# A change to a kernel

A Trainium2 kernel in raw Bass. Each change is traced through the code before it is run; then its result is given, and at the end why.

## The inputs

From the reference program:

~~~python
kernel_name = 'mk_seq_postln_d2_jaxref_r8_927d2f'
~~~

The reference program's inputs, by name, type and shape:

~~~text
L0_attn_x: float32 [4, 512, 256]
L0_attn_wq: float32 [256, 2048]
L0_attn_w_down: float32 [256, 128]
L0_attn_w_up: float32 [128, 4096]
L0_attn_wo: float32 [2048, 256]
L0_ffn_W_router: float32 [256, 8]
L0_ffn_W_gate: float32 [256, 688]
L0_ffn_W_up: float32 [256, 688]
L0_ffn_W_down: float32 [688, 256]
L0_ffn_sA_gate: float32 [256, 8]
L0_ffn_sB_gate: float32 [8, 688]
L0_ffn_sA_up: float32 [256, 8]
L0_ffn_sB_up: float32 [8, 688]
L0_ffn_sA_down: float32 [688, 8]
L0_ffn_sB_down: float32 [8, 256]
L0_ffn_A_gate: float32 [8, 256, 8]
L0_ffn_B_gate: float32 [8, 8, 688]
L0_ffn_A_up: float32 [8, 256, 8]
L0_ffn_B_up: float32 [8, 8, 688]
L0_ffn_A_down: float32 [8, 688, 8]
L0_ffn_B_down: float32 [8, 8, 256]
L0_ffn_expert_bias: float32 [8]
L1_attn_Wq: float32 [256, 2048]
L1_attn_Wk: float32 [256, 2048]
L1_attn_Wv: float32 [256, 2048]
L1_attn_Wo: float32 [2048, 256]
L1_attn_bo: float32 [256]
L1_ffn_gate_w: float32 [64, 256]
L1_ffn_w_gate: float32 [64, 256, 176]
L1_ffn_w_up: float32 [64, 256, 176]
L1_ffn_w_down: float32 [64, 176, 256]
L1_ffn_sw_gate: float32 [256, 352]
L1_ffn_sw_up: float32 [256, 352]
L1_ffn_sw_down: float32 [352, 256]
~~~

## The kernel

This version passes the check below. Parts that the changes do not touch are left out, as marked.

~~~python
from contextlib import ExitStack
import numpy as np
import concourse.bass as bass
from concourse import mybir
ALU = mybir.AluOpType
ACT = mybir.ActivationFunctionType
AX_X = mybir.AxisListType.X
F32 = mybir.dt.float32
F32R = mybir.dt.float32r
BF16 = mybir.dt.bfloat16
U32 = mybir.dt.uint32
P = 128
BATCH, T, D = 4, 512, 256
# ... lines 14 to 17 left out
HEADS, DH = 16, 128
PAIRS = HEADS // 2
STEPS = 2 * BATCH
# ... lines 21 to 43 left out
def program(nc, io, out):
    ctx = ExitStack()
    with ctx:
# ... lines 47 to 51 left out
        ps = ctx.enter_context(nc.psum_tensor("ps", [P, 8, 512], F32))
        BS, BA, BW, BO = 0, 2, 4, 7
        def place(name, kb, shape, dt=F32):
            with ExitStack() as stack:
                if kb:
                    stack.enter_context(nc.sbuf_tensor(name + "_below", [P, int(kb * 256)], F32))
                return stack.enter_context(nc.sbuf_tensor(name, shape, dt))
# ... lines 59 to 67 left out
        causal = place("causal", 74, [P, T], BF16)
        c_end = place("c_end", 170, [P, BATCH, DH])
        rope = place("rope_sb", 76, [P, 2, T])
        wq_in = place("wq_in", 80, [P, KD, 2 * DH])
        wk_in = place("wk_in", 82, [P, 2 * DH])
        wq = [place(f"wq{h}", 83 + 2 * h, [P, KD, 2 * DH], F32R) for h in range(2)]
        wk = [place(f"wk{h}", 87 + h, [P, 2 * DH], F32R) for h in range(2)]
        U = place("U", 89, [P, HEADS, D])
        U_low = place("U_low", 89, [P, HEADS, D], F32R)
        U_high = place("U_high", 174, [P, HEADS, D], F32R)
        qT = place("qT", 105, [P, 2, BATCH, T])
        kT = place("kT", 121, [P, 2, BATCH, T])
        prod = [[place(f"prod{i}{j}", 137 + 8 * i + 4 * j, [P, 2, T]) for j in range(2)] for i in range(2)]
        nm = place("nm", 153.25, [P, 2, TPB])
        rs = place("rs", 153.5, [P, 2, TPB])
        rinv = place("rinv", 153.75, [P, 2, TPB])
        wd_in = place("wd_in", 154, [P, KD, DH])
        wd = [place(f"wd{h}", 155 + h, [P, KD, DH], F32R) for h in range(2)]
        wv = place("wv", 157, [P, HEADS, DH])
        wvT = place("wvT", 191, [P, HEADS, DH])
        wo = place("wo", 174, [P, HEADS, D])
        identr = place("identr", 207, [P, P], F32R)
        probs = [place(f"probs{i}", 154 + 5 * i, [P, 10 * P]) for i in range(2)]
        pT = place("pT", 164, [P, TPB - 1, T], F32R)
        pT_low = place("pT_low", 191, [P, TPB - 1, T], F32R)
# ... lines 93 to 99 stand in the diff
        la_in = place("la_in", 143, [P, KD, NA])
        dn_low = place("dn_low", 191, [M0, FT0, D + NL], F32R)
        dn_high = [place(f"dn_high{j}", at, [M0, FT0 // 2, D + NL], F32R) for j, at in enumerate((198.6875, 150))]
        ldn = place("ldn", 140, [NL, D])
        gu = [place(f"gu{h}", 20 + 11 * h, [P, KD, 2, F0], F32R) for h in range(2)]
        lb = [place(f"lb{h}", 42 + 5.5 * h, [NL, 2, F0], F32R) for h in range(2)]
        la = [place(f"la{h}", 53 + 1.25 * h, [P, KD, NA], F32R) for h in range(2)]
        x1T = [[place(f"x1T{i}{h}", at + 4 * h, [P, KD, T], F32R) for h in range(2)] for i, at in enumerate((60, 102))]
        xaT = [place(f"xaT{h}", 56 + 12 * h, [NL, 2, T], F32R) for h in range(2)]
        gated = [place(f"gated{h}", 72 + 2 * h, [M0, T]) for h in range(2)]
        hidT = place("hidT", 76, [M0, FT0, T])
        hid_low = place("hid_low", 76, [M0, FT0, T], F32R)
        hid_high = [place(f"hid_high{j}", at, [M0, 2, T], F32R) for j, at in enumerate((170, 186, 154))]
        haT = place("haT", 88, [NL, T])
        xa = place("xa", 90, [P, TPB, 2 * NL])
        ha = place("ha", 92.5, [P, TPB, NL])
        x1s = place("x1s", 94, [P, TPB, D])
        stat = place("stat", 19.25, [P, TPB, 6])
        meanvar = place("meanvar", 19.375, [P, TPB, 2])
        vareps = place("vareps", 19.5, [P, TPB])
        rstd = place("rstd", 19.625, [P, TPB])
        sig = place("sig", 99, [P, TPB, E0])
        biased = place("biased", 99.25, [P, TPB, E0])
        top8 = place("top8", 99.5, [P, TPB, 8])
        topi = place("topi", 99.75, [P, TPB, 8], U32)
# ... lines 125 to 222 left out
        olo_ready, olo_first = x_turned, KD * BATCH
# ... lines 224 to 227 left out
        proj_ready, products_ready, roped = sem("proj_ready"), sem("products_ready"), sem("roped")
# ... lines 229 to 231 left out
        transposed, pt_copied, pv_done, ot_copied = sem("transposed"), sem("pt_copied"), sem("pv_done"), sem("ot_copied")
        uhi_ready, uhi_first = u_copied, HEADS // 2
        ulo_ready, ulo_first = c_turned, BATCH
# ... lines 235 to 252 left out
        sums_loaded_first = (16, 32, 16 * PAIRS, 16 * PAIRS)
# ... lines 254 to 287 left out
        hidhi_ready, hidhi_first = pt_copied, 4 * STEPS * PAIRS
        hidlo_ready, hidlo_first = ptlo_ready, 3 * STEPS * PAIRS
        x2_ready, x2hi_ready, x2lo_ready = sem("x2_ready"), sem("x2hi_ready"), sem("x2lo_ready")
        LOOK = 4
        PROJECTIONS = STEPS * PAIRS
# ... lines 293 to 326 left out
        def _(sp):
# ... lines 328 to 339 left out
            with sp.Fori(1, PAIRS) as g:
                load_pair(g)
            sp.wait_ge(out_ready, 2 * STEPS * (PAIRS - 2))
# ... lines 343 to 367 left out
            sp.wait_ge(roped, 4 * STEPS * PAIRS)
            load_small()
            sp.dma_start(bo_sb[:], io["L1_attn_bo"].rearrange("(a e) -> a e", a=1).broadcast_to([P, D])).then_inc(dn_loaded, 16)
            sp.wait_ge(acc_added, 4 * STEPS * PAIRS)
# ... lines 372 to 452 left out
        def _(pool):
            nc.gpsimd.memset(ident[:], 0.0).then_inc(zeroed, 1)
            nc.gpsimd.memset(causal[:], 0.0).then_inc(zeroed, 1)
            nc.gpsimd.memset(ones[:], 1.0).then_inc(consts_ready, 1)
            nc.gpsimd.memset(halfp[:], -0.5).then_inc(consts_ready, 1)
            nc.gpsimd.iota(iota8[:], pattern=[[1, 64]], base=0, channel_multiplier=0,
                           allow_small_or_imprecise_dtypes=True).then_inc(consts_ready, 1)
            pool.wait_ge(zeroed, 2)
            nc.gpsimd.affine_select(out=ident[:], in_=ident[:], compare_op=ALU.not_equal, fill=1.0, base=0,
                                    pattern=[[-1, P]], channel_multiplier=1).then_inc(consts_ready, 1)
            nc.gpsimd.affine_select(out=causal[:, T - P:T], in_=causal[:, T - P:T], compare_op=ALU.is_ge, fill=MASKED, base=0,
                                    pattern=[[-1, P]], channel_multiplier=1).then_inc(consts_ready, 1)
            def rotate(dst, b, idx, parity, scores_before):
                pool.wait_ge(products_ready, 2 * idx + 2)
                if scores_before is not None:
                    pool.wait_ge(scores_ready, scores_before)
                byc, bys = prod[parity]
                for h in range(2):
                    r = slice(64 * h, 64 * h + 64)
                    nc.gpsimd.tensor_tensor(dst[0:64, h, b, :], byc[r, 0, :], bys[r, 1, :],
                                            ALU.subtract).then_inc(roped, 1)
                    nc.gpsimd.tensor_tensor(dst[64:128, h, b, :], bys[r, 0, :], byc[r, 1, :],
                                            ALU.add).then_inc(roped, 1)
            def root(n):
                pool.wait_ge(var_ready, n)
                nc.gpsimd.tensor_tensor(rstd[:], vareps[:], halfp[:], ALU.pow).then_inc(rstd_ready, 1)
            def u_rest(j, turned):
                pool.wait_ge(roped, 4 * turned)
# ... lines 481 to 490 stand in the diff
                    pool.wait_ge(ulo_ready, ulo_first + 1)
                rotate((qT, kT)[idx % 2], idx // 2, idx, idx % 2, None)
            def pair(g, first, last):
                for n in range(STEPS - LOOK if last else STEPS):
                    b = (n + LOOK) // 2 % BATCH
                    if last and n == 2:
                        pool.wait_ge(roped, 4 * (g * STEPS + LOOK + n))
                        root(1)
                        pool.wait_ge(rstd_ready, 1)
# ... lines 500 to 510 stand in the diff
            pair(PAIRS - 1, False, True)
            def x2_rest(b):
                pool.wait_ge(x2hi_ready, b + 1)
                t = slice(b * TPB, b * TPB + TPB)
                nc.gpsimd.memset(x2[0][:, t, D - 1:D].bitcast(F32), 1.0).then_inc(x2_ones, 1)
# ... lines 516 to 523 stand in the diff
            x2_rest(0)
            pool.wait_ge(acc_added, 4 * STEPS * PAIRS)
            pool3_done = [0, 0]
            def halve(whole, hi, lo, ready, between=None):
                one = ones[0:whole.shape[0], :]
                if len(whole.shape) == 3:
                    one = one.rearrange("p (a n) -> p a n", a=1)
                nc.gpsimd.tensor_tensor(hi, whole, one.broadcast_to(list(whole.shape)), ALU.mult).then_inc(pool3, 1)
                pool3_done[1] += 1
                if between:
                    between()
                pool.wait_ge(pool3, pool3_done[0] + pool3_done[1])
                nc.gpsimd.tensor_tensor(lo, whole, hi.bitcast(F32), ALU.subtract).then_inc(ready, 1)
            def halve_wq3(p):
                j = slice(p * P, (p + 1) * P)
                halve(wq3_in[:, :, j], wq3[0][:, :, j], wq3[1][:, :, j], wq3_ready)
            def halve_wo3(p):
                halve(wo3_in[:, p, :], wo3[0][:, p, :], wo3[1][:, p, :], wo3_ready)
            def halve_wk3(c, between=None):
                pool.wait_ge(wk3_loaded, 16 * c + 16)
                if isinstance(c, int) and c == 0:
                    o = [w[:] for w in wk3_first]
                else:
                    o = [w[:, bass.ds(c - 1, 1), :, :].rearrange("p c k n -> p (c k) n") for w in wk3_later]
                halve(wk3_in[:], o[0], o[1], wk3_ready, between)
            def centre_wv3(c):
                pool.wait_ge(wv3_loaded, 32 * c + 32)
                nc.gpsimd.tensor_tensor(wv3[:], wv3_in[:], wv_end[:].rearrange("p (a n) -> p a n", a=1).broadcast_to([P, KD, CH]),
                                        ALU.subtract).then_inc(wv3_ready, 1)
# ... lines 553 to 582 left out
            def chunk3(c, first, last):
                for b in range(BATCH):
                    n = c * BATCH + b
                    for i in range(TPB):
# ... lines 587 to 590 left out
                        if not (first and b == 0 and i == 0):
# ... lines 592 to 663 left out
        def _(act):
            def copy(o, i):
                return nc.scalar.activation(o, i, ACT.Copy)
# ... lines 667 to 669 left out
            def split_wk(g):
                act.wait_ge(wk_loaded, 16 * g + 16)
                copy(wk[0][:], wk_in[:]).then_inc(wk_hi, 1)
            def x_halves(b):
                for k in range(KD):
                    act.wait_ge(x_turned, 2 * b + k + 1)
                    copy(xT[0][:, k, b * T:(b + 1) * T], ps[:, 2 * b + k, :]).then_inc(xhi_ready, 1)
            def c_halves(b):
                act.wait_ge(c_ready, b + 1)
                copy(cT[0][:, b * T:(b + 1) * T], ps[:, b, :]).then_inc(chi_ready, 1)
            def u_high(j):
                act.wait_ge(u_copied, 8 + j)
                copy(U_high[:, 2 * j:2 * j + 2, :], U[:, 2 * j:2 * j + 2, :]).then_inc(uhi_ready, 1)
            nc.scalar.dma_start(wd_in[:], io["L0_attn_w_down"].rearrange("(k p) n -> p k n", p=P)).then_inc(wd_loaded, 16)
            act.wait_ge(consts_ready, 5)
            copy(identr[:], ident[:]).then_inc(consts_ready, 1)
            x_halves(0)
            act.wait_ge(wd_loaded, 16)
            copy(wd[0][:], wd_in[:]).then_inc(wd_hi, 1)
# ... lines 689 to 696 left out
            for b in range(BATCH):
                act.wait_ge(c_turned, b + 1)
                copy(c_tok[0][:, b, :, :], ps[:, 4 + b, 0:(TPB - 1) * P].rearrange("p (i l) -> p i l", i=TPB - 1))
                copy(c_end[:, b, :], ps[:, 4 + b, (TPB - 1) * P:T]).then_inc(ctok_ready, 1)
            for j in range(4):
                act.wait_ge(wv_turned, j + 1)
                copy(wvT[:, 4 * j:4 * j + 4, :], ps[:, (0, 1, 4, 5)[j], :].rearrange("p (i l) -> p i l", i=4)).then_inc(wvT_ready, 1)
            for j in range(8):
                act.wait_ge(u_ready, j + 1)
                copy(U[:, 2 * j:2 * j + 2, :], ps[:, (6, 7, 0, 1, 4, 5, 6, 7)[j], :].rearrange("p (i l) -> p i l", i=2)).then_inc(u_copied, 1)
            u_high(0)
            def ffn_weights_halves(n):
                if n == 4:
                    act.wait_ge(gu_loaded, 32)
                    act.wait_ge(proj_ready, PROJECTIONS)
                if n == 5:
                    act.wait_ge(la_loaded, 8 * 16)
                if n == 6:
                    act.wait_ge(lb_loaded, 64)
                for m in w0_hi_at[n]:
                    halves, whole = w0_pieces[m]
                    copy(halves[0], whole).then_inc(w0_hi, 1)
            def x1_halves(b):
                for k in range(KD):
                    act.wait_ge(x1_turned, b * KD + (k + 1))
                    copy(x1T[b % 2][0][:, k, :], ps[:, x1_bank(b) + k, :]).then_inc(x1hi_ready, 1)
            def step(g, n, first, last):
                s = g * STEPS + n
                start = first and n == 0
                hh = n % 2
                def exps(i):
                    act.wait_ge(negmax_ready, 4 * s + i + 1)
                    if not (first and n < 2) and i == 0:
                        act.wait_ge(transposed, 3 * s - 3)
                    off = P * (i * (i + 1) // 2)
                    nc.scalar.activation(probs[hh][:, off:off + (i + 1) * P], ps[:, BS + i % 2, 0:(i + 1) * P], ACT.Exp,
                                         bias=nm[:, hh, i:i + 1], scale=-1.0,
                                         accum_out=rs[:, hh, i:i + 1]).then_inc(probs_ready, 1)
                exps(0)
                exps(1)
# ... lines 737 to 743 stand in the diff
                    act.wait_ge(proj_ready, s + LOOK)
                    split_wq(g + 1)
                if n == 4 and not last:
                    act.wait_ge(proj_ready, s + LOOK)
                    split_wk(g + 1)
                act.wait_ge(transposed, 3 * s + 1)
                if not start:
                    act.wait_ge(pv_done, s)
                copy(pT[:, 0, 0:2 * P], ps[:, BW + 2, 0:2 * P])
                copy(pT[:, 1, P:2 * P], ps[:, BW + 2, 2 * P:3 * P]).then_inc(pt_copied, 1)
                act.wait_ge(transposed, 3 * s + 2)
                copy(pT[:, :, 2 * P:3 * P], ps[:, BW, 0:3 * P].rearrange("p (k q) -> p k q", q=P)).then_inc(pt_copied, 1)
                act.wait_ge(transposed, 3 * s + 3)
                copy(pT[:, :, 3 * P:4 * P], ps[:, BW + 1, 0:3 * P].rearrange("p (k q) -> p k q", q=P)).then_inc(pt_copied, 1)
                copy(pT_end[:], ps[:, BW + 1, 3 * P:4 * P]).then_inc(pt_copied, 1)
                if first and n < HEADS // 2 - 1:
                    u_high(n + 1)
                if last and n == 6:
                    x1_halves(0)
                if last and n in w0_hi_at:
                    ffn_weights_halves(n)
            def pair(g, first, last):
                for n in range(STEPS):
                    step(g, n, first, last)
            pair(0, True, False)
            with act.Fori(1, PAIRS - 1) as g:
                pair(g, False, False)
            pair(PAIRS - 1, False, True)
# ... lines 772 to 779 left out
            def xa_halves(b):
                for w in range(2):
                    act.wait_ge(xa_turned, b * 2 + (w + 1))
                    copy(xaT[0][:, w, :], ps[0:NL, xa_bank(b) + w, :]).then_inc(xahi_ready, 1)
            def x2_halves(b, bank):
                for k in range(KD):
                    act.wait_ge(x2_turned, b * KD + (k + 1))
                    copy(x2T[b][0][:, k, :], ps[:, bank + k, :]).then_inc(x2Thi_ready, 1)
            def x2_rows(b):
                act.wait_ge(x2_ready, b * TPB + TPB)
                t = bass.ds(b * TPB, TPB)
                copy(x2[0][:, t, 0:D - 1], acc[:, t, 0:D - 1]).then_inc(x2hi_ready, 1)
            def dn_halves(j):
                act.wait_ge(dn_loaded, 13 * 16)
                if j:
                    act.wait_ge(acc_added, 4 * STEPS * PAIRS)
                if j == 0:
                    copy(dn_high[0][:], dn[:, 0:3, :]).then_inc(dn_hi, 1)
                else:
                    copy(dn_high[1][:, 0:1, :], dn[:, 3:4, :])
                    copy(dn_high[1][0:114, 1:3, :], dn[0:114, 4:6, :]).then_inc(dn_hi, 1)
            def ffn0(b, last):
                for m, (f, size) in enumerate(F0S):
                    act.wait_ge(gate_ready, b * FT0 + (m + 1))
                    if m >= 2:
                        act.wait_ge(hid_ready, b * FT0 + (m - 1))
                    nc.scalar.activation(gated[m % 2][0:size, :], ps[0:size, m % 2, :], ACT.Silu).then_inc(gated_ready, 1)
                    act.wait_ge(hid_ready, b * FT0 + (m + 1))
                    copy(hid_high[m // 2][0:size, m % 2, :], hidT[0:size, m, :]).then_inc(hidhi_ready, 1)
                    if b == 0 and m in (1, 2):
                        dn_halves(m - 1)
                    if m == 4 and not last:
                        x1_halves(b + 1)
                    if m == 3 and last:
                        x2_halves(0, 4)
                if not last:
                    scores0(b + 1)
                    xa_halves(b + 1)
                else:
                    x2_halves(1, 4)
                    x2_halves(2, 4)
                act.wait_ge(ha_turned, b + 1)
                copy(haT[:], ps[0:NL, 6, :]).then_inc(haT_ready, 1)
                if not last:
                    x2_rows(b)
# ... lines 825 to 831 stand in the diff
            def relu(o, i):
                return nc.scalar.activation(o, i, ACT.Relu)
            def keys(n, p, bank=1):
                act.wait_ge(k_ready, 4 * n + (p + 1))
                if p == 0 and not (isinstance(n, int) and n == 0):
                    act.wait_ge(g_ready, 2 * n)
                relu(k3[0][:, p, :], ps[:, bank, :]).then_inc(khi_ready, 1)
            def grams(n, half):
                for k in (1, 0):
                    act.wait_ge(g_ready, 2 * n + (2 - k))
                    if k == 1 and not (isinstance(n, int) and n == 0):
                        act.wait_ge(kv_ready, n)
                        act.wait_ge(ksb_ready, 16 * n)
                    copy(g3[:, k, :], ps[:, 2 + k, :]).then_inc(g_copied, 1)
                    if k == 1:
                        act.wait_ge(g_copied, 2 * n + 1)
                        nc.scalar.dma_start(ks_dram[half:half + 1, :], g3[P - 1:P, 1, :]).then_inc(ks_stored, 16)
            def turned(u):
                act.wait_ge(qt_ready, u + 1)
                if not (isinstance(u, int) and u == 0):
                    act.wait_ge(out3_ready, u)
                copy(qn3[0][:], ps[:, 4, :].rearrange("p (j t) -> p j t", j=PPC)).then_inc(qnhi_ready, 1)
            def x3_halves(b):
                for k in range(KD):
                    act.wait_ge(x3_turned, b * KD + (k + 1))
                    copy(x3T[b][0][:, k, :], ps[:, x3_bank(b, k), :]).then_inc(x3hi_ready, 1)
            def chunk3(c, first, last):
                for b in range(BATCH):
                    n = c * BATCH + b
                    for i in range(TPB):
                        u = c * (BATCH * TPB) + (b * TPB + i)
                        start = first and b == 0
# ... lines 864 to 871 left out
                        if i == 0:
# ... lines 873 to 875 left out
                            for h in range(2):
                                r = slice(64 * h, 64 * h + 64)
                                copy(kvT[0][r, :, r], ps[r, 2, :].rearrange("p (j e) -> p j e", j=PPC)[:, :, r]).then_inc(kvhi_ready, 1)
                        if i == 1:
                            for k in range(2):
# ... lines 881 to 883 left out
                                copy(kvo[0][:, 2 * k:2 * k + 2, :], ps[:, 3 + 2 * k, :].rearrange("p (j n) -> p j n", j=2)
                                     ).then_inc(kvohi_ready, 1)
                        if not (start and i == 0):
                            turned(u - 1)
# ... lines 888 to 891 left out
                        if i == 3 and last and b == 2:
                            act.wait_ge(sw_loaded, 5 * 16)
                            act.wait_ge(gw_turned, 1)
                            copy(gwT[0][:], ps[:, 5, 0:KD * E1].rearrange("p (k e) -> p k e", k=KD)).then_inc(sw_hi, 1)
                            act.wait_ge(q_ready, (BLOCKS - 1) * TPB)
                            copy(sw[0][:], sw_in[:]).then_inc(sw_hi, 1)
# ... lines 898 to 909 left out
            turned(BLOCKS * TPB - 1)
# ... lines 911 to 929 left out
            def shared_rows(b, h):
# ... lines 931 to 933 left out
                copy(o, ps[:, shared_bank(b, h), :].rearrange("p (i n) -> p i n", i=2)).then_inc(shared_done, 1)
# ... lines 935 to 954 left out
            def turned_rows(s):
# ... lines 956 to 958 left out
                copy(xsT[s % 2][:], ps[:, 0, 0:KD * P].rearrange("p (k n) -> p k n", k=KD)).then_inc(xsT_ready, 1)
# ... lines 960 to 977 left out
            for s in range(GROUPS):
                act.wait_ge(hE_turned, s + 1)
                copy(hET[:], ps[0:IH, 0, 0:2 * P].rearrange("p (k n) -> p k n", k=2)).then_inc(hET_ready, 1)
# ... lines 981 to 984 left out
                if s + 2 < GROUPS:
                    turned_rows(s + 2)
                if s in (1, 2, 3):
                    gate4(2, s - 1)
                if s in (4, 5):
                    shared_rows(2, s - 4)
                if s in (7, 8, 9):
                    gate4(3, s - 7)
                if s in (10, 11):
                    shared_rows(3, s - 10)
            outputs4(GROUPS - 1)
            for b in range(BATCH - 1):
                act.wait_ge(shift_ready, b + 1)
                for t in range(b * TPB, b * TPB + TPB):
                    nc.scalar.activation(fin[:, t, :], fin[:, t, :], ACT.Identity, bias=shift16[:, t:t + 1],
                                         scale=rstd16[:, t:t + 1]).then_inc(out_done, 1)
        @block.vector
        def _(dve):
            def rest(o, whole, hi):
                return nc.vector.tensor_tensor(o, whole, hi.bitcast(F32), ALU.subtract)
            def split_wq(g):
                dve.wait_ge(wq_hi, g + 1)
                nc.vector.scalar_tensor_tensor(out=wq[1][:], in0=wq_in[:], scalar=SCALE, in1=wq[0][:].bitcast(F32),
                                               op0=ALU.mult, op1=ALU.subtract).then_inc(wq_lo, 1)
# ... lines 1009 to 1019 stand in the diff
                for k in range(KD):
                    dve.wait_ge(xhi_ready, 2 * b + k + 1)
                    rest(xT[1][:, k, b * T:(b + 1) * T], ps[:, 2 * b + k, :],
                         xT[0][:, k, b * T:(b + 1) * T]).then_inc(xlo_ready, 1)
            def c_rests(b):
                dve.wait_ge(chi_ready, b + 1)
                rest(cT[1][:, b * T:(b + 1) * T], ps[:, b, :], cT[0][:, b * T:(b + 1) * T]).then_inc(clo_ready, 1)
            x_rests(0)
            dve.wait_ge(wd_hi, 1)
            rest(wd[1][:], wd_in[:], wd[0][:]).then_inc(wd_lo, 1)
            x_rests(1)
            x_rests(2)
            c_rests(0)
            x_rests(3)
            for b in range(1, BATCH):
                c_rests(b)
            split_wq(0)
            split_wk(0)
            for b in range(BATCH):
                dve.wait_ge(ctok_ready, b + 1)
                rest(c_tok[1][:, b, :, :], ps[:, 4 + b, 0:(TPB - 1) * P].rearrange("p (i l) -> p i l", i=TPB - 1),
                     c_tok[0][:, b, :, :]).then_inc(clo_ready, 1)
            dve.wait_ge(rope_loaded, 16)
            dve.wait_ge(consts_ready, 5)
            for idx in range(LOOK - 1):
                products(idx, idx % 2, idx < 2)
# ... lines 1046 to 1051 left out
            def settle_by_memset():
                settle()
                nc.vector.memset(scratch[:], 0.0)
            def tiles(b):
                return [acc[:, bass.ds(b * TPB + i, 1), :] for i in range(TPB)]
            def statistics(tiles, n):
                nc.vector.memset(scratch[:], 0.0)
                for i, a in enumerate(tiles):
                    link(nc.vector.bn_stats(stat[:, i, :], a))
                settle_by_memset()
                for i in range(len(tiles)):
                    link(nc.vector.bn_aggr(meanvar[:, i, :], stat[:, i, :]))
                settle()
                nc.vector.tensor_scalar(vareps[:], meanvar[:, :, 1], EPS, None, ALU.add).then_inc(var_ready, 1)
                if n is not None:
                    dve.wait_ge(rstd_ready, n)
            def step(g, n, first, last):
                s = g * STEPS + n
                hh = n % 2
                def top(i):
                    dve.wait_ge(scores_ready, 4 * s + i + 1)
                    dve.sem_inc(scores_seen, 1)
                    row = ps[:, BS + i % 2, 0:(i + 1) * P]
                    nc.vector.tensor_tensor_reduce(out=row, in0=row, in1=causal[:, T - (i + 1) * P:T], scale=-1.0, scalar=-MASKED,
                                                   op0=ALU.add, op1=ALU.min, accum_out=nm[:, hh, i:i + 1]).then_inc(negmax_ready, 1)
# ... lines 1077 to 1083 stand in the diff
                    add(s - 1, (n - 1) % STEPS)
                dve.wait_ge(probs_ready, 4 * s + 4)
                nc.vector.reciprocal(rinv[:, hh, :], rs[:, hh, :]).then_inc(rinv_ready, 1)
                dve.wait_ge(pt_copied, 4 * s + 1)
                rest(pT_low[:, 0, 0:2 * P], ps[:, BW + 2, 0:2 * P], pT[:, 0, 0:2 * P])
                rest(pT_low[:, 1, P:2 * P], ps[:, BW + 2, 2 * P:3 * P], pT[:, 1, P:2 * P]).then_inc(ptlo_ready, 1)
                for i in (2, 3):
                    dve.wait_ge(pt_copied, 4 * s + 2 * i - 2)
                    q = slice(i * P, (i + 1) * P)
                    rest(pT_low[:, :, q], ps[:, BW + i - 2, 0:3 * P].rearrange("p (k q) -> p k q", q=P), pT[:, :, q]).then_inc(ptlo_ready, 1)
                if n == 3 and not last:
                    split_wq(g + 1)
                if n == 4 and not last:
                    split_wk(g + 1)
                if last:
                    if n == 2:
                        dve.wait_ge(acc_added, 4 * s)
                        statistics(tiles(0), None)
                    if n == 3:
                        dve.wait_ge(rstd_ready, 1)
                        for i, a in enumerate(tiles(0)):
                            nc.vector.tensor_scalar(a, a, meanvar[:, i, 0:1], rstd[:, i:i + 1],
                                                    ALU.subtract, ALU.mult).then_inc(x1_ready, 1)
                    if n == 6:
                        x1_rests(0)
                    if n in w0_lo_at:
                        for m in w0_lo_at[n]:
                            halves, whole = w0_pieces[m]
                            dve.wait_ge(w0_hi, w0_first + m + 1)
                            rest(halves[1], whole, halves[0]).then_inc(w0_lo, 1)
            def x1_rests(b):
                for k in range(KD):
                    dve.wait_ge(x1hi_ready, b * KD + (k + 1))
                    rest(x1T[b % 2][1][:, k, :], ps[:, x1_bank(b) + k, :], x1T[b % 2][0][:, k, :]).then_inc(x1lo_ready, 1)
# ... lines 1118 to 1128 left out
            def pair(g, first, last):
                for n in range(STEPS):
                    step(g, n, first, last)
            pair(0, True, False)
            with dve.Fori(1, PAIRS - 1) as g:
                pair(g, False, False)
            pair(PAIRS - 1, False, True)
            def norm1(b):
                statistics(tiles(b), 2 * b)
                dve.wait_ge(x1_turned, 2 * b)
                for i, a in enumerate(tiles(b)):
                    nc.vector.tensor_scalar(x1s[:, i, :], a, meanvar[:, i, 0:1], rstd[:, i:i + 1],
                                            ALU.subtract, ALU.mult).then_inc(x1_ready, 1)
                for i, a in enumerate(tiles(b)):
                    link(nc.vector.tensor_scalar(a, a, meanvar[:, i, 0:1], rstd[:, i:i + 1], ALU.subtract, ALU.mult))
# ... lines 1144 to 1182 left out
            def xa_rests(b):
                for w in range(2):
                    dve.wait_ge(xahi_ready, b * 2 + (w + 1))
                    rest(xaT[1][:, w, :], ps[0:NL, xa_bank(b) + w, :], xaT[0][:, w, :]).then_inc(xalo_ready, 1)
            def x2_rests(b, bank):
                for k in range(KD):
                    dve.wait_ge(x2Thi_ready, b * KD + (k + 1))
                    rest(x2T[b][1][:, k, :], ps[:, bank + k, :], x2T[b][0][:, k, :]).then_inc(x2Tlo_ready, 1)
            def norm2(b):
                for i, a in enumerate(tiles(b)):
                    nc.vector.tensor_scalar(a, a, meanvar[:, i, 0:1], rstd[:, i:i + 1],
                                            ALU.subtract, ALU.mult).then_inc(x2_ready, 1)
# ... lines 1195 to 1198 left out
            def hid_rest(b, m):
                size = F0S[m][1]
                dve.wait_ge(hidhi_ready, hidhi_first + b * FT0 + (m + 1))
                rest(hid_low[0:size, m, :], hidT[0:size, m, :], hid_high[m // 2][0:size, m % 2, :]).then_inc(hidlo_ready, 1)
            def dn_rest(j):
                dve.wait_ge(dn_hi, dn_first + j + 1)
                if j == 0:
                    rest(dn_low[:, 0:3, :], dn[:, 0:3, :], dn_high[0][:]).then_inc(dn_lo, 1)
                else:
                    rest(dn_low[:, 3:4, :], dn[:, 3:4, :], dn_high[1][:, 0:1, :])
                    rest(dn_low[0:114, 4:6, :], dn[0:114, 4:6, :], dn_high[1][0:114, 1:3, :]).then_inc(dn_lo, 1)
# ... lines 1210 to 1231 left out
                    route0(b + 1)
                else:
                    x2_rests(1, 4)
                    link(add_bias(1))
                for i in range(TPB):
                    if last and i == 2:
                        x2_rests(2, 4)
                        link(add_bias(2))
                    dve.wait_ge(down_ready, b * TPB + (i + 1))
                    nc.vector.tensor_tensor(ha[:, i, :].rearrange("p (e r) -> p e r", r=R0),
                                            ps[:, i, D:D + NL].rearrange("p (e r) -> p e r", r=R0),
                                            wexp[:, i, :].rearrange("p (e r) -> p e r", r=1).broadcast_to([P, 1 + E0, R0]),
                                            ALU.mult).then_inc(ha_ready, 1)
                if not last:
                    dve.wait_ge(ha_ready, b * TPB + TPB)
                    take_weights()
                    xa_rests(b + 1)
                for i, a in enumerate(tiles(b)):
                    dve.wait_ge(ffn_ready, b * TPB + (i + 1))
                    nc.vector.tensor_tensor(a, a, ps[:, i:i + 1, 0:D], ALU.add).then_inc(ffn_added, 1)
                dve.wait_ge(ffn_added, b * TPB + TPB)
                if not last:
                    statistics(tiles(b), 2 * b + 3)
                    norm2(b)
            dve.wait_ge(la_loaded, 8 * 16)
            link(nc.vector.memset(wnext[:], 1.0 / R0))
            route0(0)
            take_weights()
            add(STEPS * PAIRS - 1, STEPS - 1)
            xa_rests(0)
            dve.wait_ge(acc_added, 4 * STEPS * PAIRS)
            for b in range(BATCH):
                ffn0(b, b == BATCH - 1)
            def relu_rest(o, whole, hi):
                return nc.vector.scalar_tensor_tensor(out=o, in0=whole, scalar=0.0, in1=hi.bitcast(F32),
                                                      op0=ALU.max, op1=ALU.subtract)
            def keys(n, p, bank=1):
                dve.wait_ge(khi_ready, 4 * n + (p + 1))
                relu_rest(k3[1][:, p, :], ps[:, bank, :], k3[0][:, p, :]).then_inc(klo_ready, 1)
            def turned(u):
                dve.wait_ge(qnhi_ready, u + 1)
                rest(qn3[1][:], ps[:, 4, :].rearrange("p (j t) -> p j t", j=PPC), qn3[0][:]).then_inc(qnlo_ready, 1)
            def add3(u, tile):
                a = acc[:, tile, :]
                dve.wait_ge(out3_ready, u + 1)
                nc.vector.tensor_tensor(a, a, ps[:, 6 + tile % 2, 0:D], ALU.add).then_inc(added3, 1)
            def statistics16(b, source, between=None):
                for t in range(b * TPB, b * TPB + TPB):
                    if between is not None and t == b * TPB + TPB // 2:
                        between()
                    link(nc.vector.bn_stats(stat16[:, t, :], source[:, t, :]))
                settle()
                for t in range(b * TPB, b * TPB + TPB):
                    link(nc.vector.bn_aggr(meanvar16[:, t, :], stat16[:, t, :]))
                settle()
                at = slice(b * TPB, b * TPB + TPB)
                nc.vector.tensor_scalar(vareps16[:, at], meanvar16[:, at, 1], EPS, None, ALU.add).then_inc(var_ready, 1)
            def rows4(b):
                dve.wait_ge(rstd_ready, b + 9)
                for i in range(TPB):
                    t = b * TPB + i
                    nc.vector.tensor_scalar(rows[b][:, i, 0:D], acc[:, t, :], meanvar16[:, t, 0:1], rstd16[:, t:t + 1],
                                            ALU.subtract, ALU.mult).then_inc(x3_ready, 1)
            def x3_rests(b):
                for k in range(KD):
                    dve.wait_ge(x3hi_ready, b * KD + (k + 1))
                    rest(x3T[b][1][:, k, :], ps[:, x3_bank(b, k), :], x3T[b][0][:, k, :]).then_inc(x3lo_ready, 1)
# ... lines 1299 to 1302 left out
            def chunk3(c, first, last):
                for b in range(BATCH):
                    n = c * BATCH + b
                    for i in range(TPB):
                        u = c * (BATCH * TPB) + (b * TPB + i)
                        start = first and b == 0
# ... lines 1309 to 1319 left out
                        if i == 0:
                            dve.wait_ge(kvhi_ready, 2 * n + 2)
                            for h in range(2):
                                r = slice(64 * h, 64 * h + 64)
                                rest(kvT[1][r, :, r], ps[r, 2, :].rearrange("p (j e) -> p j e", j=PPC)[:, :, r],
                                     kvT[0][r, :, r]).then_inc(kvlo_ready, 1)
                        if i == 1:
                            for k in range(2):
                                dve.wait_ge(kvohi_ready, 2 * n + (k + 1))
                                at = slice(2 * k, 2 * k + 2)
                                rest(kvo[1][:, at, :], ps[:, 3 + 2 * k, :].rearrange("p (j n) -> p j n", j=2),
                                     kvo[0][:, at, :]).then_inc(kvolo_ready, 1)
                        if not (start and i == 0):
                            turned(u - 1)
# ... lines 1334 to 1349 left out
                        if first and b == 1 and i == 1:
# ... lines 1351 to 1354 left out
                        if last and b == 2 and i == 3:
                            dve.wait_ge(sw_hi, 1)
                            rest(gwT[1][:], ps[:, 5, 0:KD * E1].rearrange("p (k e) -> p k e", k=KD), gwT[0][:]).then_inc(sw_lo, 1)
                            rows4(0)
                            dve.wait_ge(sw_hi, 2)
                            rest(sw[1][:], sw_in[:], sw[0][:]).then_inc(sw_lo, 1)
# ... lines 1361 to 1372 left out
            turned(BLOCKS * TPB - 1)
# ... lines 1374 to 1486 left out
            def rest_of_outputs(s):
                dve.wait_ge(y_scaled, s + 1)
                nc.vector.scalar_tensor_tensor(out=y_rest[s % 2][:], in0=ps[:, 3, 0:D], scalar=wslot[:, s:s + 1], in1=y_in[s % 2][:],
                                               op0=ALU.mult, op1=ALU.subtract).then_inc(y_rest_ready, 1)
# ... lines 1491 to 1552 left out
            def last_tiles():
                b = BATCH - 1
                dve.wait_ge(rstd_ready, 13 + b)
                for t in range(b * TPB, b * TPB + TPB):
                    nc.vector.tensor_scalar(fin[:, t, :], fin[:, t, :], meanvar16[:, t, 0:1], rstd16[:, t:t + 1],
                                            ALU.subtract, ALU.mult).then_inc(last_done, 1)
# ... lines 1559 to 1566 left out
        def _(pe):
# ... lines 1568 to 1605 left out
            def project(which, b, idx, g):
                if not (isinstance(idx, int) and idx == 0):
                    pe.wait_ge(products_ready, 2 * idx)
# ... lines 1609 to 1619 left out
                pe.wait_ge(wvo_loaded, 32)
                for j in range(4):
                    if j == 2:
                        pe.wait_ge(ctok_ready, 4)
                        pe.wait_ge(clo_ready, BATCH + 4)
                    for i in range(4):
                        last = pe.transpose(ps[:, (0, 1, 4, 5)[j], i * P:(i + 1) * P], wv[:, 4 * j + i, :], ident[:])
                    last.then_inc(wv_turned, 1)
            def multiply_wv_wo(j):
                pe.wait_ge(wvT_ready, max(j // 2 + 1, (1, 1, 1, 2, 3, 4, 1, 1)[j]))
                if j >= 6:
                    pe.wait_ge(u_copied, j - 5)
                for i in range(2):
                    last = pe.matmul(ps[:, (6, 7, 0, 1, 4, 5, 6, 7)[j], i * D:(i + 1) * D], wvT[:, 2 * j + i, :],
                                     wo[:, 2 * j + i, :], start=True, stop=True)
                last.then_inc(u_ready, 1)
            project(0, 0, 0, 0)
            turn_wv()
            multiply_wv_wo(0)
            for idx in range(1, LOOK):
                project(idx % 2, idx // 2, idx, 0)
                for j in range(3 * idx - 2, min(3 * idx + 1, 8)):
                    multiply_wv_wo(j)
            pe.wait_ge(u_copied, 4)
            def pv_and(s, n):
# ... lines 1645 to 1651 stand in the diff
                                  start=k == 0 and h == 0, stop=False)
                pe.wait_ge(pt_copied, 4 * s + 4)
                pe.matmul(ps[:, BO, 3 * P:T], c_end[:, b, :], pT_end[:], start=False, stop=False)
                pe.wait_ge(ptlo_ready, 3 * s + 3)
                for k in range(TPB - 1):
                    last = pe.matmul(ps[:, BO, k * P:T], c_tok[0][:, b, k, :], pT_low[:, k, k * P:T],
# ... lines 1658 to 1664 stand in the diff
                                  part[:, bass.ds(2 * g + n % 2, 1), :], start=i % 2 == 0 and part is U_high, stop=False,
                                  skip_group_check=True)
                pe.wait_ge(olo_ready, olo_first + s + 1)
                for i in range(TPB):
                    last = pe.matmul(ps[:, BW + i // 2, (i % 2) * D:(i % 2 + 1) * D], oT_low[:, i * P:(i + 1) * P],
                                     U_high[:, bass.ds(2 * g + n % 2, 1), :], start=False, stop=True,
                                     skip_group_check=True)
                    if i % 2:
                        last.then_inc(out_ready, 1)
            def turn_x1(b):
                pe.wait_ge(x1_ready, b * TPB + TPB)
                if b:
                    pe.wait_ge(xalo_ready, b * 2)
                rows_in = x1s if b else acc
                for k in range(KD):
                    for i in range(TPB):
                        last = pe.transpose(ps[:, x1_bank(b) + k, i * P:(i + 1) * P], rows_in[:, i, k * P:(k + 1) * P], ident[:])
                    last.then_inc(x1_turned, 1)
            def step(g, n, first, last_pair):
                s = g * STEPS + n
                b, hh = n // 2, n % 2
                before = (s - 1, g if n else g - 1, (n - 1) % STEPS)
                def scores(i):
                    if not (first and n == 0 and i < 2):
                        pe.wait_ge(probs_ready, 4 * s + i - 1)
# ... lines 1690 to 1692 left out
                pe.wait_ge(roped, g * (4 * STEPS) + 4 * (2 * b + 2))
                scores(0)
                scores(1)
                if not (first and n == 0):
# ... lines 1697 to 1699 left out
                if first and n == 1:
                    pe.wait_ge(ulo_ready, ulo_first + 1)
                if not (first and n == 0):
                    project_out(*before)
                if n + LOOK < STEPS or not last_pair:
                    project((n + LOOK) % 2, (n + LOOK) // 2 % BATCH, s + LOOK, g if n + LOOK < STEPS else g + 1)
                if n == 6 and last_pair:
                    pe.wait_ge(products_ready, 2 * PROJECTIONS)
                    turn_x1(0)
                for i in range(TPB):
                    pe.wait_ge(probs_ready, 4 * s + i + 1)
                    if first and n == 0 and i == 0:
                        pe.wait_ge(u_copied, 8)
                    if not (first and n == 0):
# ... lines 1714 to 1724 left out
            def pair(g, first, last):
                for n in range(STEPS):
                    step(g, n, first, last)
            pair(0, True, False)
            pe.wait_ge(ulo_ready, ulo_first + HEADS // 2)
            with pe.Fori(1, PAIRS - 1) as g:
                pair(g, False, False)
            pair(PAIRS - 1, False, True)
# ... lines 1733 to 1760 left out
            def ffn0(b, first, last_one):
# ... lines 1762 to 1769 left out
                for m in range(2):
                    for w in range(2):
                        if not first:
                            pe.wait_ge(ffn_added, (b - 1) * TPB + 2 * w + m + 1)
                        if not (first and w):
# ... lines 1775 to 1792 left out
                if first:
# ... lines 1794 to 1823 left out
            pv_and(STEPS * PAIRS - 1, STEPS - 1)
            pe.wait_ge(w0_lo, w0_first + 5)
            base_products(0, 0, 1)
            project_out(STEPS * PAIRS - 1, PAIRS - 1, STEPS - 1)
# ... lines 1828 to 1914 left out
            def chunk3(c, first, last):
                for b in range(BATCH):
                    n = c * BATCH + b
                    for i in range(TPB):
                        u = c * (BATCH * TPB) + (b * TPB + i)
                        start = first and b == 0
# ... lines 1921 to 1955 left out
                        if i == 3 and not (last and b == 3):
                            if first and b < 3:
# ... lines 1958 to 2175 left out
~~~

## The check

Each version is built for the chip and then run in the instruction-level simulator with its race detector on. The run must end, and the outputs must be finite and agree with the reference within bounds. A version can fail by a data race, a semaphore race, a deadlock, NaN or inf, wrong values, a read of memory that it has not written, or a refusal by the build. The simulator fills memory that was never written with NaN and refuses most reads of bytes that still belong to an earlier tile.

## Change 1, to the kernel above

~~~diff
--- before.py
+++ after.py
@@ -93,7 +93,6 @@
         pT_end = place("pT_end", 207, [P, P])
         oT_high = place("oT_high", 172, [P, T], F32R)
         oT_low = place("oT_low", 197, [P, T], F32R)
-        oT = place("oT", 197, [P, T])
         gu_in = place("gu_in", 89, [P, KD, 2, F0])
         lb_in = place("lb_in", 137, [NL, 2, F0])
         dn = place("dn", 174, [M0, FT0, D + NL])
@@ -481,10 +480,6 @@
                 pool.wait_ge(uhi_ready, uhi_first + j + 1)
                 nc.gpsimd.tensor_tensor(U_low[:, 2 * j:2 * j + 2, :], U[:, 2 * j:2 * j + 2, :],
                                         U_high[:, 2 * j:2 * j + 2, :].bitcast(F32), ALU.subtract).then_inc(ulo_ready, 1)
-            def o_rest(s, turned):
-                pool.wait_ge(roped, 4 * turned)
-                pool.wait_ge(ot_copied, 2 * s + 2)
-                nc.gpsimd.tensor_tensor(oT_low[:], oT[:], oT_high[:].bitcast(F32), ALU.subtract).then_inc(olo_ready, 1)
             for idx in range(LOOK):
                 if idx == LOOK - 1:
                     u_rest(0, idx)
@@ -500,11 +495,10 @@
                     before = g * (4 * STEPS) + 4 * (2 * (n // 2) - 2)
                     if first and n < STEPS - LOOK:
                         before = None
-                    o_rest(g * STEPS + n, g * STEPS + (LOOK + n))
-                    pool.wait_ge(olo_ready, olo_first + g * STEPS + (n + 1))
                     rotate((qT, kT)[n % 2], b, g * STEPS + (LOOK + n), n % 2, before)
                     if first and n < HEADS // 2 - 1:
                         u_rest(n + 1, LOOK + n + 1)
+                        pool.wait_ge(ulo_ready, ulo_first + n + 2)
             pair(0, True, False)
             with pool.Fori(1, PAIRS - 1) as g:
                 pair(g, False, False)
@@ -516,8 +510,6 @@
                 nc.gpsimd.memset(x2[1][:, t, D - 1:D].bitcast(F32), 0.0).then_inc(x2_ones, 1)
                 nc.gpsimd.tensor_tensor(x2[1][:, t, 0:D - 1], acc[:, t, 0:D - 1], x2[0][:, t, 0:D - 1].bitcast(F32),
                                         ALU.subtract).then_inc(x2lo_ready, 1)
-            for s in range(PROJECTIONS - LOOK, PROJECTIONS):
-                o_rest(s, PROJECTIONS)
             pool.wait_ge(roped, 4 * PROJECTIONS)
             root(2)
             root(3)
@@ -737,7 +729,6 @@
                 if not start:
                     act.wait_ge(pv_done, s)
                     copy(oT_high[:], ps[:, BO, :]).then_inc(ot_copied, 1)
-                    copy(oT[:], ps[:, BO, :]).then_inc(ot_copied, 1)
                 exps(2)
                 exps(3)
                 if n == 3 and not last:
@@ -825,7 +816,6 @@
             scores0(0)
             act.wait_ge(pv_done, STEPS * PAIRS)
             copy(oT_high[:], ps[:, BO, :]).then_inc(ot_copied, 1)
-            copy(oT[:], ps[:, BO, :]).then_inc(ot_copied, 1)
             xa_halves(0)
             for b in range(BATCH):
                 ffn0(b, b == BATCH - 1)
@@ -1009,11 +999,16 @@
             def split_wk(g):
                 dve.wait_ge(wk_hi, g + 1)
                 rest(wk[1][:], wk_in[:], wk[0][:]).then_inc(wk_lo, 1)
-            def products(idx, parity, early):
+            def o_rest(s):
+                dve.wait_ge(ot_copied, s + 1)
+                rest(oT_low[:], ps[:, BO, :], oT_high[:]).then_inc(olo_ready, 1)
+            def products(idx, parity, early, between=None):
                 dve.wait_ge(proj_ready, idx + 1)
                 if not early:
                     dve.wait_ge(roped, 4 * idx - 4)
                 for w in range(2):
+                    if w and between is not None:
+                        o_rest(between)
                     nc.vector.tensor_tensor(prod[parity][w][:], ps[:, BA:BA + 2, :],
                                             rope[:, w:w + 1, :].broadcast_to([P, 2, T]), ALU.mult).then_inc(products_ready, 1)
             def x_rests(b):
@@ -1077,7 +1072,9 @@
                 top(0)
                 top(1)
                 if n <= STEPS - LOOK or not last:
-                    products(s + (LOOK - 1), (n + 1) % 2, False)
+                    products(s + (LOOK - 1), (n + 1) % 2, False, None if first and n == 0 else s - 1)
+                else:
+                    o_rest(s - 1)
                 top(2)
                 top(3)
                 if not (first and n == 0):
@@ -1645,7 +1642,7 @@
                 b = n // 2
                 pe.wait_ge(pt_copied, 4 * s + 3)
                 if not isinstance(s, int) or s > 0:
-                    pe.wait_ge(ot_copied, 2 * s)
+                    pe.wait_ge(olo_ready, olo_first + s)
                 for k in range(TPB - 1):
                     for h in range(2):
                         pe.matmul(ps[:, BO, k * P:T], c_tok[h][:, b, k, :], pT[:, k, k * P:T],
@@ -1658,7 +1655,7 @@
                                      start=False, stop=k == TPB - 2)
                 last.then_inc(pv_done, 1)
             def project_out(s, g, n):
-                pe.wait_ge(ot_copied, 2 * s + 1)
+                pe.wait_ge(ot_copied, s + 1)
                 for i in range(TPB):
                     for part in (U_high, U_low):
                         pe.matmul(ps[:, BW + i // 2, (i % 2) * D:(i % 2 + 1) * D], oT_high[:, i * P:(i + 1) * P],
~~~

### Trace

1. The diff, hunk by hunk.
   - The `oT` placement at 197 KiB goes.
   - Pool loses the helper `o_rest(s, turned)`.
   - Pool's `pair` loses its `o_rest` call and its `olo_ready` wait. After `u_rest(n + 1, ...)` it gains `pool.wait_ge(ulo_ready, ulo_first + n + 2)`.
   - Pool's tail loop `for s in range(PROJECTIONS - LOOK, PROJECTIONS): o_rest(s, PROJECTIONS)` goes.
   - Act `step` loses the second copy of bank `BO` (7), so `ot_copied` rises by 1 per step instead of 2.
   - Act's tail loses the same second copy.
   - Vector gains `o_rest(s)`, which reads bank 7 and `oT_high`, writes `oT_low` and increments `olo_ready`. `products` gains `between`.
   - Vector `step` passes `s - 1` as `between`, or calls `o_rest(s - 1)` in an `else`.
   - PE `pv_and` waits on `olo_ready, olo_first + s` instead of `ot_copied, 2 * s`.
   - PE `project_out` waits on `ot_copied, s + 1` instead of `2 * s + 1`.

2. Operands of the new instruction. `rest(oT_low[:], ps[:, BO, :], oT_high[:])` is a VectorE `tensor_tensor` with one PSUM input and one SBUF input, all [128, 512]. The Trainium skill's PSUM page allows one PSUM tensor input on VectorE, and here there is one. The output is 4 bytes wide and goes to SBUF. Legal.

3. Who writes the bytes read? Is bank 7 complete when Vector reads it? Act does `wait_ge(pv_done, s)`, then the copy to `oT_high` with `ot_copied` +1. Vector waits `ot_copied, s + 1` in `o_rest(s)`. At s = 0 the value 1 comes from Act's copy in step 1, which follows `pv_done` 1. Both `oT_high` and the bank are written, and Act's read has completed, so Act and Vector do not meet in bank 7.

4. Can PE refill bank 7 during Vector's read? `pv_and(s)` waits `olo_ready >= olo_first + s`, with `olo_first = KD * BATCH`, that is 2 * 4 = 8. For s = 1 it needs 9, which `o_rest(0)` brings. For s = 30 it needs 38, brought by `o_rest(29)`. `o_rest` itself follows Act's copy, so both readers are finished. Closed by the new wait.

5. Can `oT_low` be overwritten while PE still reads it? `o_rest(s - 1)` follows `pv_done` s, raised by the last matmul of `pv_and(s - 1)`. The printed order puts `project_out(s - 2)` before that in the PE stream, since step s - 1 calls `project_out(*before)` before the next step. The TensorE page says matmuls start and complete in program order, so `pv_done` s implies those reads ended. `oT_high` is rewritten only after the same `pv_done`, and `pv_and` had waited for the preceding `o_rest`. No overlap.

6. Space under `oT_low`. It spans 197 to 199 KiB, and `pT_low` is 3 * 512 * 4 = 6 KiB from 191, ending at 197. `wvT` (191 to 199) is read by PE before the pairs start, and `pv_done` comes later in PE order. Closed.

7. Does the new wait inside `products` form a cycle in a middle step, s = 20? Vector does `top(0)`, `top(1)`, then the first product, then `o_rest(19)`, which wants `ot_copied` 20. Act gives it after `exps(0)`, `exps(1)` and `pv_done` 20. Those exponentials need only `top(0)` and `top(1)`, already issued. `pv_done` 20 needs `pv_and(19)`: `pt_copied` and `ptlo_ready` of step 19, supplied earlier by Act and Vector, and `olo_ready` 8 + 19, supplied by `o_rest(18)` in step 19. PE reaches it after `scores(0)` and `scores(1)`. The project that follows waits for `products_ready` after its `project_out`, and `project_out(19)` needs `olo_ready` 28, which `o_rest(19)` gives without needing that project. No cycle in the middle.

8. Pool. `u_rest(0, ...)` makes `ulo_ready` first + 1, and `u_rest(n + 1)` raises it to first + n + 2, which is just what the new wait asks. With n = 0 to 6 the last value is first + 8, the one PE awaits before its loop. Removing `o_rest` leaves `rotate` with its own `products_ready` wait. Its `before` wait on scores is unchanged.

9. Counts at the end. `STEPS * PAIRS` is 8 * 8 = 64. Which calls of the new `o_rest` exist? In the first pair n = 0 passes `None`. Every other step passes `s - 1`: s = 1 gives 0. In the last pair (s = 56 to 63) n = 0 to 4 meets `n <= STEPS - LOOK` and goes through `products`, covering 55 to 59. n = 5, 6, 7 take the `else` and cover 60, 61, 62. The calls are therefore 0 to 62, 63 of them.

10. Is there a call for s = 63? Act's tail still waits `pv_done, STEPS * PAIRS` and raises `ot_copied` to 64. On Vector the printed tail reads `route0(0)`, `take_weights()`, `add(STEPS * PAIRS - 1, STEPS - 1)`, `xa_rests(0)`, with no `o_rest` and no hunk there. The Vector `o_rest` is a name introduced by this diff, so unchanged left-out Vector lines have no reason to call it. The Pool loop that made 60 to 63 is deleted. The remainder for s = 63 has no producer.

11. Who waits for it? PE calls `project_out(STEPS * PAIRS - 1, PAIRS - 1, STEPS - 1)`. Its kept line `pe.wait_ge(olo_ready, olo_first + s + 1)` asks for 8 + 64 = 72. `olo_ready` is `x_turned`: 8 increments from the x transposes plus 63 from Vector make 71. Could the shared semaphore gain one elsewhere? `olo_first` is the count of earlier increments, and no printed line adds more. PE stops before the low-half matmuls. Their `out_ready` increments never come, so Vector's `add(63, 7)`, SP's wait on `acc_added, 4 * STEPS * PAIRS` and the rest stand still.

12. Weighing. Steps 2 to 8 show the steady state ordered, with no race met before the tail. The missing 64th increment is certain on every schedule, and the run is expected to stall at the last `project_out`, with PE one count short of 72.

Verdict before the run: it deadlocks (chance of passing: 3 in 100).

### Result

The version deadlocked.

~~~text
DeadlockException: Deadlock detected!
simulate(): machine quiescent with 38 timeline(s) still parked — deadlock:
  core 0 I-110: parked on SemWait { wait: SyncWait { sync_type: semaphore, id: 142, ant_name: Some("acc_added"), wait_mode: sem_ge_imm, wait_value: Some(256), wait_reg: None }, receive_overhead_ns: 0 }
  core 0 I-1975: parked on SemWait { wait: SyncWait { sync_type: semaphore, id: 241, ant_name: Some("xa_turned"), wait_mode: sem_ge_imm, wait_value: Some(1), wait_reg: None }, receive_overhead_ns: 8 }
  core 0 I-4396: parked on SemWait { wait: SyncWait { sync_type: semaphore, id: 141, ant_name: Some("out_ready"), wait_mode: sem_ge_imm, wait_value: Some(127), wait_reg: None }, receive_overhead_ns: 11 }
  core 0 I-571: parked on SemWait { wait: SyncWait { sync_type: semaphore, id: 232, ant_name: Some("var_ready"), wait_mode: sem_ge_imm, wait_value: Some(2), wait_reg: None }, receive_overhead_ns: 35 }
[cut]
~~~

## Trying a fix

Steps 9 to 11 found this fault. The cut message fits them: `out_ready` 127 is the first count of `add(63, 7)` on Vector, `acc_added` 256 is `4 * STEPS * PAIRS`, and `xa_turned` 1 puts Act past its last `ot_copied`. Vector must supply `o_rest(63)` before that `add`.

~~~diff
--- before.py
+++ after.py
@@ -1255,4 +1255,5 @@
             route0(0)
             take_weights()
+            o_rest(STEPS * PAIRS - 1)
             add(STEPS * PAIRS - 1, STEPS - 1)
             xa_rests(0)
~~~

Vector already reached this `add`, and Act had passed its last copy, so `ot_copied` 64 is available there and no cycle forms. `olo_ready` then reaches 72, `project_out` finishes, and PE cannot refill bank 7 before both readers are done. The remaining risk is a left-out line that still expects two `ot_copied` counts per step, or a race in the tail that the stall hid. Neither looks likely. Chance of passing: 85 in 100.

The patched version passed the check.

The run confirms that `o_rest(63)` is reached and that no fault showed behind the stall; the patched version was not run on a chip. The patch cures the fault: the last low half is really computed from bank 7, and the move from Pool to Vector is kept whole. Tying `out_ready` 127 to Vector's `add(63, 7)` guesses at the left-out body of `add`, though the value fits it.

## Why change 1 failed

The rule is the code's own count: `project_out(s)` multiplies `oT_low` only after `olo_first + s + 1` increments, so each of the 64 steps needs one `o_rest`. Before the change Pool's deleted tail loop over `range(PROJECTIONS - LOOK, PROJECTIONS)` gave the last four. A semaphore that never reaches the awaited value would hang a chip too (not run).

The trace in hindsight. The trace's verdict was right, by the real cause; steps 9 to 11 decided it. One sentence of step 7 is too strong: `exps(0)` needs more than `top(0)`, since the printed `act.wait_ge(transposed, 3 * s - 3)` also holds it. At s = 20 that asks for 57, the transposes of steps 0 to 18, which PE issues before step 20, so step 7's conclusion stands. Step 10 rested partly on left-out Vector lines, arguing that unchanged lines would not call a new name; the deadlock and the pass of the patched version, whose one new line is that call, settle that doubt.

To carry over. When per-step work moves to another engine, count its calls over the first, middle and last steps against the highest count that a wait asks for. The last call must stand where its engine reaches it without needing anything that follows that wait.
